# A change to a kernel

A Trainium2 kernel in raw Bass. Each change is traced through the code before it is run; then its result is given, and at the end why.

## The inputs

From the reference program:

~~~python
kernel_name = 'mk_decoder_postln_d1_seqx_r4_99ec3c'
~~~

The reference program's inputs, by name, type and shape:

~~~text
x: float32 [4, 1024, 256]
ctx_768: float32 [4, 64, 192]
mask_BxS2_bf1: bool [4, 64]
L0_attn_norm1_w: float32 [256]
L0_attn_norm2_w: float32 [256]
L0_attn_in_proj_w: float32 [1024, 256]
L0_attn_in_proj_b: float32 [1024]
L0_attn_conv_w: float32 [512, 1, 4]
L0_attn_conv_b: float32 [512]
L0_attn_x_proj_w: float32 [96, 512]
L0_attn_dt_proj_w: float32 [512, 64]
L0_attn_dt_proj_b: float32 [512]
L0_attn_A_log: float32 [512, 16]
L0_attn_D_ssm: float32 [512]
L0_attn_out_proj_w: float32 [256, 512]
L0_attn_out_proj_b: float32 [256]
L0_attn_proj_write_w: float32 [256, 256]
L0_attn_proj_read_w: float32 [256, 256]
L0_attn_decay: float32 []
L0_xattn_Wq: float32 [256, 256]
L0_xattn_Wk: float32 [192, 256]
L0_xattn_Wv: float32 [192, 256]
L0_xattn_Wo: float32 [256, 256]
L0_ffn_Wg: float32 [256, 8]
L0_ffn_bg: float32 [8]
L0_ffn_W1: float32 [8, 256, 1024]
L0_ffn_b1: float32 [8, 1024]
L0_ffn_W2: float32 [8, 1024, 256]
L0_ffn_b2: float32 [8, 256]
L0_ffn_gamma: float32 [256]
L0_ffn_beta: float32 [256]
~~~

## The kernel

This version passes the check below. Parts that the changes do not touch are left out, as marked.

~~~python
from contextlib import ExitStack
import numpy as np
import concourse.bass as bass
from concourse import mybir
ALU = mybir.AluOpType
ACT = mybir.ActivationFunctionType
AX = mybir.AxisListType
F32 = mybir.dt.float32
I32 = mybir.dt.int32
U32 = mybir.dt.uint32
U8 = mybir.dt.uint8
P = 128
# ... lines 13 to 18 left out
RING = 4
BANK = 512
def offsets(stages):
    at, first = 0, {}
    for name, count in stages:
        first[name] = at
        at += count
    return first, at
def decoder_layer(nc, x, ctxT, ctx_mask, norm1_w, norm2_w, in_wT, in_b, conv_w, conv_b, xp_wT, dt_wT, dt_b,
                  A_log, D_ssm, out_wT, out_b, write_wT, read_wT, decay, Wq, Wk, Wv, Wo,
                  Wg, bg, W1, b1, W2, b2, gamma, beta, out):
    B, T, D = x.shape
    DI = out_wT.shape[0]
    NS = A_log.shape[2]
    R = dt_wT.shape[0]
    TAPS = conv_w.shape[2]
    CD, M = ctxT.shape[1], ctxT.shape[2]
    HEADS = 16
    HD = D // HEADS
    E = Wg.shape[1]
    HID = W1.shape[2]
    TT = T // P
    KD = D // P
    KI = DI // P
    HALF = T // 2
    JT = HALF // P
    KH = HID // P
    CH = B * T // BANK
    NT = B * T // P
    CP = CD // 2
    VW = HD + 1
# ... lines 50 to 55 left out
    MEM_S = [(i, h) for i in range(TT) for h in range(2) if (h + 1) * JT > i]
# ... lines 57 to 67 left out
    def bank_a(stage, j):
        return (OFF_A[stage] + j) % RING
# ... lines 70 to 77 stand in the diff
        def sem(name):
            return ctx.enter_context(nc.semaphore(name))
# ... lines 80 to 85 stand in the diff
        out_w_sb = sb("out_w_sb", [P, KI, D])
        xp_w_sb = sb("xp_w_sb", [P, KI, R + 2 * NS])
        dt_w_sb = sb("dt_w_sb", [R, DI])
        write_w_sb = sb("write_w_sb", [P, KD, D])
        read_w_sb = sb("read_w_sb", [P, KD, D])
# ... lines 91 to 122 left out
        def carve(n):
            at[0] += n
            assert at[0] <= WORDS, at
            return arena[:, at[0] - n:at[0]]
        xin = carve(TT * D).rearrange("p (t d) -> p t d", d=D)
        x1 = carve(TT * D).rearrange("p (t d) -> p t d", d=D)
        base = carve(TT * D).rearrange("p (t d) -> p t d", d=D)
# ... lines 130 to 163 left out
        attT = h_flat[:, KD * T:2 * KD * T].rearrange("p (k t) -> p k t", k=KD)
        prob = da_flat[:, 0:2 * 2 * BANK].rearrange("p (u n c) -> p u n c", u=2, n=2)
        probT = da_flat[:, 2 * 2 * BANK:4 * 2 * BANK].rearrange("p (u n c) -> p u n c", u=2, n=2)
        att = pre_flat[:, 0:2 * D].rearrange("p (u d) -> p u d", u=2)
        kblk = pre_flat[:, 1024:1024 + KD * 8 * M].rearrange("p (k h m) -> p k h m", k=KD, h=8)
# ... lines 169 to 194 stand in the diff
        beta_sb = sb("beta_sb", [P, D])
# ... lines 196 to 201 stand in the diff
        wv_sb = gate[0:CP, 2, 0:2 * D].rearrange("p (c d) -> p c d", c=2)
        w_loaded = sem("w_loaded")
        x_loaded = sem("x_loaded")
        act_full, act_drained = sem("act_full"), sem("act_drained")
        dve_full, dve_drained = sem("dve_full"), sem("dve_drained")
        consts_step = sem("consts_step")
        consts_ready = sem("consts_ready")
# ... lines 209 to 234 left out
        ln_done = sem("ln_done")
        blocks_ready = sem("blocks_ready")
# ... lines 237 to 256 stand in the diff
        def unit(b, m, s, half):
            return b * (2 * UNITS) + s * 2 + (m * UNITS + half)
        def score_job(t, n):
# ... lines 260 to 270 stand in the diff
            (out_w_sb[:, :, :], out_wT.rearrange("(k p) f -> p k f", p=P)),
            (xp_w_sb[:, :, :], xp_wT.rearrange("(k p) f -> p k f", p=P)),
            (dt_w_sb[:, :], dt_wT),
            (write_w_sb[:, :, :], write_wT.rearrange("(k p) f -> p k f", p=P)),
            (read_w_sb[:, :, :], read_wT.rearrange("(k p) f -> p k f", p=P)),
# ... lines 276 to 285 left out
            (out_b_sb[:, :], out_b.rearrange("(a n) -> a n", a=1).broadcast_to([P, D])),
            (lng[:, 0:1], decay.rearrange("(a n) -> a n", a=1).broadcast_to([P, 1])),
            (mask_u8[:, :, :], ctx_mask.rearrange("(a b) m -> a b m", a=1)),
            (wk_sb[:, :, :], Wk.rearrange("(c p) f -> p c f", p=CP)),
# ... lines 290 to 302 stand in the diff
            sp.dma_start(xin, x[0].rearrange("(t p) d -> p t d", p=P)).then_inc(x_loaded, 16)
            for dst, src in loads:
                sp.dma_start(dst, src).then_inc(w_loaded, 16)
# ... lines 306 to 330 stand in the diff
                sp.dma_start(out_v[:, q * TT:(q + 1) * TT, :], acc[:, q * TT:(q + 1) * TT, :]).then_inc(stored, 16)
# ... lines 332 to 350 stand in the diff
                               base=M - 1, pattern=[[0, 1]], channel_multiplier=-1).then_inc(consts_ready, 1)
            pool.affine_select(out=pairmask[:, 1:2], in_=pairmask[:, 1:2], compare_op=ALU.is_ge, fill=0.0,
                               base=-M, pattern=[[0, 1]], channel_multiplier=1).then_inc(consts_ready, 1)
            pool.wait_ge(act_setup, 5)
            pool.affine_select(out=strip[:, :], in_=strip[:, :], compare_op=ALU.is_ge, fill=0.0, base=-1,
                               pattern=[[1, T]], channel_multiplier=-1).then_inc(consts_ready, 1)
            pool.sem_inc(g_ready, JT + 1)
            with pool.Fori(0, B) as b:
                for m in range(2):
# ... lines 360 to 375 left out
                    with pool.Fori(0, NS) as s:
                        for half in range(2):
# ... lines 378 to 381 left out
                            for j in range(JT):
                                pool.tensor_scalar(g[:, half, j, :], uT[:, half * JT + j, :], bcol[:, half, j:j + 1],
                                                   1.0, ALU.mult, ALU.mult).then_inc(g_ready, 1)
                pool.wait_ge(dve_drained, job_d(b, "mo1", TT // 2) + RING)
                pool.wait_ge(sum01, b + 1)
                pool.tensor_tensor(base[:, :, :], base[:, :, :], o2[:, :, :], ALU.add).then_inc(base_ready, 1)
# ... lines 388 to 393 stand in the diff
            act.wait_ge(eps_ready, 2)
# ... lines 395 to 400 left out
            act.activation(lng[:, 3:4], lng[:, 2:3], ACT.Ln, bias=1.0).then_inc(act_setup, 1)
            act.wait_ge(dve_setup, 4)
            act.activation(strip[:, :], strip[:, :], ACT.Exp, scale=lng[:, 5:6]).then_inc(act_setup, 1)
            def drain(job, bank, dst, width=BANK, func=ACT.Copy, **kw):
                act.wait_ge(act_full, job + 1)
                act.activation(dst, psA[:, bank, 0:width], func, **kw).then_inc(act_drained, 1)
# ... lines 407 to 474 left out
            with act.Fori(0, B) as b:
# ... lines 476 to 488 left out
                def rest_of(t):
                    for n in range(2):
                        drain(job_a(b, "probs", 3 * t + n), bank_a("probs", 3 * t + n), probT[:, t % 2, n, :])
                    act.wait_ge(act_full, job_a(b, "probs", 3 * t + 2) + 1)
                    act.activation(attT[:, :, t * P:(t + 1) * P], psA[:, bank_a("probs", 3 * t + 2), 0:KD * P]
                                   .rearrange("p (k t) -> p k t", k=KD), ACT.Copy).then_inc(act_drained, 1)
# ... lines 495 to 499 left out
                root_of(rt[:, :], aggr[:, :, 1], 1.0, (ln_stats, b * (4 * TT) + 4 * TT))
# ... lines 501 to 524 stand in the diff
        def _(pe):
            def claim_a(job):
                pe.wait_ge(act_drained, job + 1)
            def claim_d(job):
                pe.wait_ge(dve_drained, job + 1)
            def turn(b, stage, src):
                for j in range(2 * KD):
                    k, half = j // 2, j % 2
                    claim_a(job_a(b, stage, j))
                    for t in range(JT):
                        mm = pe.transpose(psA[:, bank_a(stage, j), t * P:(t + 1) * P],
                                          src[:, half * JT + t, k * P:(k + 1) * P], ident[:, :])
                    mm.then_inc(act_full, 1)
            def product(out_ap, pairs):
                for i, (lhs, rhs) in enumerate(pairs):
                    mm = pe.matmul(out_ap, lhs, rhs, start=i == 0, stop=i == len(pairs) - 1)
                return mm
            def token_rows(bank, ps, t0, lhs, rhs, tiles):
                for r in range(2):
                    mm = product(ps[:, bank, r * D:(r + 1) * D],
# ... lines 545 to 551 stand in the diff
                    .then_inc(dve_full, 1)
            for j in range(B // 2):
                claim_d(KD + j)
                for r in range(2):
                    mm = product(psD[:, KD + j, r * D:(r + 1) * D],
                                 [(ctx_sb[:, c, 2 * j + r, :], wv_sb[:, c, :]) for c in range(2)])
                mm.then_inc(dve_full, 1)
            def mamba(b, m):
# ... lines 560 to 562 left out
                pe.wait_ge(act_drained, job_a(b, f"xnT{m}", 2 * KD) + RING)
# ... lines 564 to 575 left out
                for j in range(2):
                    claim_a(job_a(b, f"bc{m}", j))
                    for t in range(JT):
                        mm = product(psA[:, bank_a(f"bc{m}", j), t * 2 * NS:(t + 1) * 2 * NS],
# ... lines 580 to 637 left out
            with pe.Fori(0, B) as b:
# ... lines 639 to 687 left out
                def weigh(t):
                    for n in range(2):
                        pe.wait_ge(expo, b * (2 * TT) + (2 * t + n + 1))
                        claim_a(job_a(b, "probs", 3 * t + n))
                        for q in range(4):
                            mm = pe.transpose(psA[:, bank_a("probs", 3 * t + n), q * P:(q + 1) * P],
# ... lines 694 to 697 left out
                    for q in range(HEADS // 2):
                        mm = pe.matmul(psD[:, bank_d("score", out_job(t)), q * 2 * VW:(q + 1) * 2 * VW],
# ... lines 700 to 702 left out
                def turn_heads(t):
                    pe.wait_ge(dve_drained, job_d(b, "score", out_job(t)) + 1 + RING)
                    claim_a(job_a(b, "probs", 3 * t + 2))
                    for k in range(KD):
                        mm = pe.transpose(psA[:, bank_a("probs", 3 * t + 2), k * P:(k + 1) * P],
# ... lines 708 to 716 left out
                for j in range(TT // 2):
                    claim_d(job_d(b, "wo", j))
                    token_rows(bank_d("wo", j), psD, 2 * j, attT, wo_sb, KD).then_inc(dve_full, 1)
            pe.wait_ge(x2_loaded, 16)
            for j in range(KD * CH):
                k, c = j % KD, j // KD
                claim_a(END_A + j)
                for t in range(4):
                    mm = pe.transpose(psA[:, j % RING, t * P:(t + 1) * P], x2[:, 4 * c + t, k * P:(k + 1) * P], ident[:, :])
                mm.then_inc(act_full, 1)
            pe.wait_ge(act_drained, END_A + KD * CH + RING)
            for j in range(4):
                claim_d(END_D + j)
                for t in range(8):
# ... lines 731 to 773 stand in the diff
            dve.sem_inc(scanned, KI + 1)
# ... lines 775 to 781 stand in the diff
            dve.tensor_scalar(lng[:, 4:5], lng[:, 0:1], -1.0, 0.0, ALU.mult, ALU.max).then_inc(dve_setup, 1)
            dve.wait_ge(act_setup, 4)
            dve.tensor_scalar(negA[:, :, :], alog_sb[:, :, :], -1.0, None, ALU.mult).then_inc(dve_setup, 1)
            dve.wait_ge(dve_setup, 3)
# ... lines 786 to 792 stand in the diff
            for j in range(B // 2):
                dve.wait_ge(dve_full, KD + j + 1)
                dve.tensor_copy(vdup[:, 2 * j:2 * j + 2, :].rearrange("p b d -> p (b d)"), psD[:, KD + j, :])\
                   .then_inc(dve_drained, 1)
            def mamba(b, m):
# ... lines 798 to 801 left out
                dve.reciprocal(rs[:, :], rt[:, :]).then_inc(inverse, 1)
# ... lines 803 to 905 left out
            with dve.Fori(0, B) as b:
# ... lines 907 to 934 left out
                def less_max(t):
                    for n in range(2):
                        j = score_job(t, n)
                        bank = psD[:, bank_d("score", j), :].rearrange("p (h m) -> p h m", h=8)
# ... lines 939 to 946 left out
                def normalise(t):
                    bank = psD[:, bank_d("score", out_job(t)), 0:HEADS * VW].rearrange("p (h d) -> p h d", h=HEADS)
# ... lines 949 to 961 left out
                for j in range(TT // 2):
                    dve.wait_ge(dve_full, job_d(b, "wo", j) + 1)
                    dve.tensor_tensor(base[:, 2 * j:2 * j + 2, :].rearrange("p t d -> p (t d)"),
                                      psD[:, bank_d("wo", j), :],
                                      xa[:, 2 * j:2 * j + 2, :].rearrange("p t d -> p (t d)"), ALU.add)\
                       .then_inc(dve_drained, 1)
                dve.wait_ge(dve_drained, job_d(b, "wo", TT // 2) + RING)
                layer_norm(b, 1, base, x2_out)
            for j in range(4):
                dve.wait_ge(dve_full, END_D + j + 1)
                dve.tensor_tensor(logit[:, 8 * j:8 * j + 8, :], psD[:, (END_D + j) % RING, 0:8 * E]
# ... lines 973 to 1027 stand in the diff
                n += 1
                ins.then_inc(fin_step, 1)
            def norm(q, r):
                for t in range(TT):
                    fin(dve.bn_stats(fstats[:, q % 2, t, :], acc[:, q * TT + t, :]))
                dve.wait_ge(fin_step, n)
# ... lines 1034 to 1036 left out
                fin(dve.reciprocal(frt[:, q % 2, r, :], frt[:, q % 2, r, :]))
                dve.wait_ge(fin_step, n)
                for t in range(TT):
                    fin(dve.tensor_scalar(acc[:, q * TT + t, :], acc[:, q * TT + t, :], faggr[:, q % 2, t, 0:1],
                                          frt[:, q % 2, r, t:t + 1], ALU.subtract, ALU.mult))
# ... lines 1042 to 1047 stand in the diff
                fin(dve.tensor_tensor(rows, rows, beta_sb[:, :].unsqueeze(1).broadcast_to([P, TT, D]), ALU.add))
                dve.wait_ge(fin_step, n)
                fin(dve.tensor_tensor(rows, rows, x2[:, q * TT:(q + 1) * TT, :], ALU.add))
                dve.wait_ge(fin_step, n)
                norm(q, 1)
                assert n == FIN_PER * (q + 1)
def _layouts(np, a):
    def vec(v):
        return v.reshape(-1, 128).T
    def rows(v):
        return v.reshape(v.shape[0] // 128, 128, -1).transpose(1, 0, 2)
    return {
# ... lines 1060 to 1063 left out
        "xp_wT": a["L0_attn_x_proj_w"].T, "dt_wT": a["L0_attn_dt_proj_w"].T, "dt_b": vec(a["L0_attn_dt_proj_b"]),
        "A_log": rows(a["L0_attn_A_log"]), "D_ssm": vec(a["L0_attn_D_ssm"]),
        "out_wT": a["L0_attn_out_proj_w"].T, "out_b": a["L0_attn_out_proj_b"],
        "write_wT": a["L0_attn_proj_write_w"].T, "read_wT": a["L0_attn_proj_read_w"].T,
# ... lines 1068 to 1074 stand in the diff
    import numpy as _np
    import concourse.bacc as _bacc
# ... lines 1077 to 1089 left out
~~~

## The check

Each version is built for the chip and then run in the instruction-level simulator with its race detector on. The run must end, and the outputs must be finite and agree with the reference within bounds. A version can fail by a data race, a semaphore race, a deadlock, NaN or inf, wrong values, a read of memory that it has not written, or a refusal by the build. The simulator fills memory that was never written with NaN and refuses most reads of bytes that still belong to an earlier tile.

## Change 1, to the kernel above

~~~diff
--- before.py
+++ after.py
@@ -70,8 +70,8 @@
     def bank_d(stage, j):
         return (OFF_D[stage] + j) % RING
     END_A, END_D = B * PER_A, SETUP_D + B * PER_D
-    OFF_FA, PRE_FA = offsets([("x2T", KD * CH), ("combT", NT // 4)])
-    OFF_FD, PRE_FD = offsets([("logits", 4), ("b2", NT // 2)])
+    TILES = 2 * B * T // P + E
+    STEPS = B * T // P
     with ExitStack() as ctx:
         def sb(name, shape, dt=F32):
             return ctx.enter_context(nc.sbuf_tensor(name, shape, dt))
@@ -80,6 +80,8 @@
         psA = ctx.enter_context(nc.psum_tensor("psA", [P, RING, BANK], F32))
         psD = ctx.enter_context(nc.psum_tensor("psD", [P, RING, BANK], F32))
         x2_dram = nc.dram_tensor("x2_dram", (NT, P, D), F32, kind="Internal").ap()
+        xs_dram = nc.dram_tensor("xs_dram", ((TILES + 1) * P, D), F32, kind="Internal").ap()
+        ys_dram = nc.dram_tensor("ys_dram", (TILES * P, D), F32, kind="Internal").ap()
         ident = sb("ident", [P, P])
         ones = sb("ones", [P, P])
         in_w_sb = sb("in_w_sb", [P, KD, 2 * DI])
@@ -169,26 +171,38 @@
         vblk = pre_flat[:, 2048:2048 + HEADS * VW].rearrange("p (q r d) -> p q r d", r=2, d=VW)
         at[0] = 0
         x2 = carve(NT * D).rearrange("p (t d) -> p t d", d=D)
-        acc = carve(NT * D).rearrange("p (t d) -> p t d", d=D)
-        x2T = carve(NT * D).rearrange("p (k t) -> p k t", k=KD)
+        ys = carve(TILES * D).rearrange("p (t d) -> p t d", d=D)
+        ys_flat = ys.rearrange("p t d -> p (t d)")
+        tile_in = carve(D)
+        x2T = ys_flat[:, 0:NT * D].rearrange("p (k t) -> p k t", k=KD)
+        picked = ys_flat[:, 0:2 * NT * D].rearrange("p (r t d) -> p r t d", r=2, d=D)
         w1_sb = carve(2 * KD * HID).rearrange("p (u k f) -> p u k f", u=2, k=KD)
-        w2_flat = carve(2 * KH * D)
-        w2_sb = w2_flat.rearrange("p (u k f) -> p u k f", u=2, k=KH)
-        hT_flat = carve(KH * BANK)
-        hT = hT_flat.rearrange("p (k t) -> p k t", k=KH)
-        combT = hT_flat[0:E, 0:NT * P]
+        w2_sb = carve(2 * KH * D).rearrange("p (u k f) -> p u k f", u=2, k=KH)
+        b1_sb = carve(2 * HID).rearrange("p (u f) -> p u f", u=2)
+        b2_sb = carve(2 * D).rearrange("p (u f) -> p u f", u=2)
+        hid = carve(HID)
+        act_hid = carve(HID)
+        hidT = carve(HID).rearrange("p (k t) -> p k t", k=KH)
+        tileT = carve(KD * P).rearrange("p (k t) -> p k t", k=KD)
         small = in_w_sb[:, :, :].rearrange("p k f -> p (k f)")
-        logit = small[:, 0:NT * E].rearrange("p (t e) -> p t e", e=E)
-        top = small[:, NT * E:2 * NT * E].rearrange("p (t e) -> p t e", e=E)
-        topi = small[:, 2 * NT * E:3 * NT * E].bitcast(U32).rearrange("p (t e) -> p t e", e=E)
-        comb = small[:, 3 * NT * E:4 * NT * E].rearrange("p (t e) -> p t e", e=E)
-        hot = small[:, 4 * NT * E:5 * NT * E].rearrange("p (t e) -> p t e", e=E)
-        topf = small[:, 5 * NT * E:6 * NT * E].rearrange("p (t e) -> p t e", e=E)
-        rest = small[:, 6 * NT * E:7 * NT * E].rearrange("p (k t) -> p k t", k=8)
+        small2 = out_w_sb[:, :, :].rearrange("p k f -> p (k f)")
+        def by_expert(words, n):
+            return words[:, n * NT * E:(n + 1) * NT * E].rearrange("p (t e) -> p t e", e=E)
+        logit, top, topf, sel1, sel2, sel, cum = (by_expert(small, n) for n in range(7))
+        topi = by_expert(small, 7).bitcast(U32)
+        place, total, weighed = (by_expert(small2, n) for n in range(3))
+        rest = small2[:, 3 * NT * E:4 * NT * E].rearrange("p (k t) -> p k t", k=8)
+        over = write_w_sb[:, 0, :].rearrange("p (e j) -> p e j", e=E)
+        steps = write_w_sb[:, 1, :].rearrange("p (e j) -> p e j", e=E)
+        steps_i = read_w_sb[:, 1, :].bitcast(I32).rearrange("p (e j) -> p e j", e=E)
+        count = read_w_sb[:, 0, 0:E]
+        ends = read_w_sb[:, 0, E:2 * E]
+        firsts = read_w_sb[:, 0, 2 * E:3 * E]
+        bound = sb("bound", [P, E + 1], I32)
+        slot = sb("slot", [P, 2, NT], U32)
+        below = sb("below", [P, P])
         wg_sb = sb("wg_sb", [P, KD, E])
         bg_sb = sb("bg_sb", [P, E])
-        b1_sb = sb("b1_sb", [P, E, KH])
-        b2_sb = sb("b2_sb", [E, D])
         expert_id = sb("expert_id", [P, E])
         expert_i = sb("expert_i", [P, E], I32)
         gamma_sb = sb("gamma_sb", [P, D])
@@ -196,6 +210,8 @@
         fstats = sb("fstats", [P, 2, TT, 6])
         faggr = sb("faggr", [P, 2, TT, 2])
         frt = sb("frt", [P, 2, 2, TT])
+        zeros = sb("zeros", [P, 4 * D])
+        acc = picked[:, 0]
         iota_i = base[:, 0:T // D, :].rearrange("p t d -> p (t d)").bitcast(I32)
         ctx_sb = gate[0:CP, 0, 0:2 * B * 2 * M].rearrange("p (c b m) -> p c b m", c=2, b=B)
         wk_sb = gate[0:CP, 1, 0:2 * D].rearrange("p (c d) -> p c d", c=2)
@@ -237,20 +253,35 @@
         score_max = sem("score_max")
         expo = sem("expo")
         sum_inv = sem("sum_inv")
-        mix_ready = sem("mix_ready")
         route_step = sem("route_step")
-        w1_loaded = [sem("w1_loaded0"), sem("w1_loaded1")]
-        w2_loaded = [sem("w2_loaded0"), sem("w2_loaded1")]
+        gap_exp = sem("gap_exp")
+        routed = sem("routed")
+        steps_ready = sem("steps_ready")
+        xs_zeroed = sem("xs_zeroed")
+        xs_sorted = sem("xs_sorted")
+        xs_loaded = sem("xs_loaded")
+        w_ready = [sem("w_ready0"), sem("w_ready1")]
+        tileT_full = sem("tileT_full")
+        tileT_ready = sem("tileT_ready")
+        hid_full = sem("hid_full")
+        hid_ready = sem("hid_ready")
+        gelu_ready = sem("gelu_ready")
+        turn_full = sem("turn_full")
+        hidT_ready = sem("hidT_ready")
+        y_full = sem("y_full")
+        y_ready = sem("y_ready")
+        y_stored = sem("y_stored")
+        picked_in = [sem(f"picked_in{q}") for q in range(B)]
         x2_stored = sem("x2_stored")
         x2_loaded = sem("x2_loaded")
         eps_ready = sem("eps_ready")
         expert_ready = sem("expert_ready")
-        gap_exp = sem("gap_exp")
         fin_step = sem("fin_step")
         fin_root = sem("fin_root")
         fin_pool = sem("fin_pool")
         stored = sem("stored")
         waits_passed = sem("waits_passed")
+        CONSTS = 10
         UNITS = 2 * NS
         def alone(engine):
             engine.sem_inc(waits_passed, 1)
@@ -260,11 +291,10 @@
             return n if t == 0 else 3 * t - 1 + n
         def out_job(t):
             return 3 * t + 4 if t + 1 < TT else 3 * TT - 1
-        ROUTE_TOP = 2 * NT
-        ROUTE_DIFF = ROUTE_TOP + 2
-        ROUTE_ALL = ROUTE_DIFF + 5
+        GAP_STEP = NT + 1
+        SEL_STEP = GAP_STEP + NT + 4
         FIN_NORM = 3 * TT + 1
-        FIN_PER = 2 * FIN_NORM + 3
+        FIN_PER = TT + TT + 2 * FIN_NORM + 3
         block = ctx.enter_context(nc.Block())
         loads = [
             (in_w_sb[:, :, :], in_wT.rearrange("(k p) f -> p k f", p=P)),
@@ -290,13 +320,20 @@
             (wv_sb[:, :, :], Wv.rearrange("(c p) f -> p c f", p=CP)),
             (wg_sb[:, :, :], Wg.rearrange("(k p) f -> p k f", p=P)),
             (bg_sb[:, :], bg.rearrange("(a n) -> a n", a=1).broadcast_to([P, E])),
-            (b2_sb[:, :], b2),
             (gamma_sb[:, :], gamma.rearrange("(a n) -> a n", a=1).broadcast_to([P, D])),
             (beta_sb[:, :], beta.rearrange("(a n) -> a n", a=1).broadcast_to([P, D])),
-            (b1_sb[:, :, :], b1),
         ] + [(ctx_sb[:, :, b, r * M:(r + 1) * M], ctxT[b].rearrange("(c p) m -> p c m", p=CP))
              for b in range(B) for r in range(2)]
         LOADED = 16 * len(loads)
+        def load_expert(engine, e, r):
+            one = bass.ds(e, 1)
+            engine.dma_start(w1_sb[:, r, :, :], W1[one].rearrange("a (k p) f -> p (a k) f", p=P)).then_inc(w_ready[r], 16)
+            engine.dma_start(w2_sb[:, r, :, :], W2[one].rearrange("a (k p) f -> p (a k) f", p=P)).then_inc(w_ready[r], 16)
+            engine.dma_start(b1_sb[:, r, :], b1[one, :].broadcast_to([P, HID])).then_inc(w_ready[r], 16)
+            engine.dma_start(b2_sb[:, r, :], b2[one, :].broadcast_to([P, D])).then_inc(w_ready[r], 16)
+        def expert_tiles(engine, e):
+            return (engine.value_load(bound[0:1, bass.ds(e, 1)], min_val=0, max_val=TILES - 1),
+                    engine.value_load(bound[0:1, bass.ds(e + 1, 1)], min_val=1, max_val=TILES))
         @block.sync
         def _(sp):
             sp.sem_inc(x2_stored, 16)
@@ -306,25 +343,30 @@
             def keep_x2(b):
                 sp.wait_ge(ln_done, b * (2 * TT) + 2 * TT)
                 sp.dma_start(x2_dram[bass.ds(b * TT, TT)].rearrange("t p d -> p t d"), x2_out).then_inc(x2_stored, 16)
+            sp.wait_ge(consts_ready, 1)
+            rows = xs_dram.rearrange("(p r) d -> p (r d)", p=P)
+            for c in range(-(-(TILES + 1) // 4)):
+                lo, hi = c * 4 * D, min((c + 1) * 4 * D, (TILES + 1) * D)
+                sp.dma_start(rows[:, lo:hi], zeros[:, 0:hi - lo]).then_inc(xs_zeroed, 16)
             with sp.Fori(0, B - 1) as b:
                 sp.wait_ge(sum01, b + 1)
                 sp.dma_start(xin, x[bass.ds(b + 1, 1)].rearrange("a (t p) d -> p (a t) d", p=P))\
                   .then_inc(x_loaded, 16)
                 keep_x2(b)
             keep_x2(B - 1)
-            for e in range(2):
-                sp.dma_start(w1_sb[:, e, :, :], W1[e].rearrange("(k p) f -> p k f", p=P)).then_inc(w1_loaded[e], 16)
-                sp.dma_start(w2_sb[:, e, :, :], W2[e].rearrange("(k p) f -> p k f", p=P)).then_inc(w2_loaded[e], 16)
             sp.wait_ge(x2_stored, 16 * B + 16)
             sp.dma_start(x2, x2_dram.rearrange("t p d -> p t d")).then_inc(x2_loaded, 16)
-            with sp.Fori(1, E // 2) as pair:
-                for r in range(2):
-                    e = pair * 2
-                    sp.wait_ge(dve_full, e * (CH * 2) + (END_D + PRE_FD + (r - 1) * CH * 2))
-                    sp.dma_start(w1_sb[:, r, :, :], W1[bass.ds(e + r, 1)].rearrange("a (k p) f -> p (a k) f", p=P))\
-                      .then_inc(w1_loaded[r], 16)
-                    sp.dma_start(w2_sb[:, r, :, :], W2[bass.ds(e + r, 1)].rearrange("a (k p) f -> p (a k) f", p=P))\
-                      .then_inc(w2_loaded[r], 16)
+            for e in range(2):
+                load_expert(sp, e, e)
+            sp.wait_ge(xs_sorted, 16 * 2 * NT)
+            sp.wait_ge(routed, 1)
+            sp.dma_start(tile_in, xs_dram[0:P, :]).then_inc(xs_loaded, 16)
+            tiles = sp.value_load(bound[0:1, E:E + 1], min_val=E, max_val=TILES)
+            with sp.Fori(0, tiles) as i:
+                sp.wait_ge(tileT_full, i + 2)
+                sp.wait_ge(xs_loaded, i * 16 + 16)
+                alone(sp)
+                sp.dma_start(tile_in, xs_dram[bass.ds(i * P + P, P), :]).then_inc(xs_loaded, 16)
             out_v = out.rearrange("b (t p) d -> p (b t) d", p=P)
             for q in range(B):
                 sp.wait_ge(fin_step, FIN_PER * (q + 1))
@@ -332,19 +374,22 @@
             sp.wait_ge(stored, 16 * B)
         @block.gpsimd
         def _(pool):
-            step = 0
+            pool.memset(zeros[:, :], 0.0).then_inc(consts_ready, 1)
             pool.memset(ident[:, :], 0.0).then_inc(consts_step, 1)
             pool.memset(ones[:, :], 1.0).then_inc(consts_ready, 1)
             pool.memset(headmask[:, :], 1.0 / float(HD) ** 0.5).then_inc(consts_step, 1)
             pool.memset(pairmask[:, :], 1.0).then_inc(consts_step, 1)
+            pool.memset(below[:, :], 1.0).then_inc(consts_step, 1)
             pool.iota(iota_i, pattern=[[1, T]], base=-1, channel_multiplier=-1).then_inc(consts_ready, 1)
             pool.iota(expert_i[:, :], pattern=[[1, E]], base=0, channel_multiplier=0).then_inc(consts_ready, 1)
-            pool.wait_ge(consts_step, 3)
+            pool.wait_ge(consts_step, 4)
+            pool.affine_select(out=below[:, :], in_=below[:, :], compare_op=ALU.is_ge, fill=0.0, base=-1,
+                               pattern=[[1, P]], channel_multiplier=-1).then_inc(consts_ready, 1)
             pool.affine_select(out=ident[:, :], in_=ident[:, :], compare_op=ALU.not_equal, fill=1.0, base=0,
                                pattern=[[-1, P]], channel_multiplier=1).then_inc(consts_ready, 1)
             pool.affine_select(out=headmask[:, :], in_=headmask[:, :], compare_op=ALU.is_ge, fill=0.0, base=0,
                                pattern=[[-HD, 8]], channel_multiplier=1).then_inc(consts_step, 1)
-            pool.wait_ge(consts_step, 4)
+            pool.wait_ge(consts_step, 5)
             pool.affine_select(out=headmask[:, :], in_=headmask[:, :], compare_op=ALU.is_ge, fill=0.0, base=HD - 1,
                                pattern=[[HD, 8]], channel_multiplier=-1).then_inc(consts_ready, 1)
             pool.affine_select(out=pairmask[:, 0:1], in_=pairmask[:, 0:1], compare_op=ALU.is_ge, fill=0.0,
@@ -388,6 +433,36 @@
                 pool.wait_ge(base_ready, b * 2 + 1)
                 alone(pool)
                 pool.tensor_scalar(base[:, :, :], base[:, :, :], SHRINK, 1.0, ALU.mult, ALU.mult).then_inc(base_ready, 1)
+            pool.iota(steps_i, pattern=[[0, E], [P, STEPS]], base=0, channel_multiplier=0).then_inc(steps_ready, 1)
+            pool.wait_ge(xs_zeroed, 16 * -(-(TILES + 1) // 4))
+            pool.wait_ge(x2_loaded, 16)
+            pool.wait_ge(routed, 1)
+            for r in range(2):
+                for t in range(NT):
+                    pool.indirect_dma_start(xs_dram, bass.IndirectOffsetOnAxis(slot[:, r, t:t + 1], 0), x2[:, t, :], None)\
+                        .then_inc(xs_sorted, 16)
+            def keep_results(e):
+                first, end = expert_tiles(pool, e)
+                with pool.Fori(first, end) as i:
+                    pool.wait_ge(y_ready, i + 2)
+                    alone(pool)
+                    pool.dma_start(ys_dram[bass.ds(i * P, P), :], ys[:, bass.ds(i, 1), :].rearrange("p o d -> p (o d)"))\
+                        .then_inc(y_stored, 16)
+                return end
+            with pool.Fori(0, E // 2 - 1) as pair:
+                for r in range(2):
+                    end = keep_results(pair * 2 + r)
+                    pool.wait_ge(y_ready, end + 1)
+                    alone(pool)
+                    load_expert(pool, pair * 2 + (r + 2), r)
+            for e in range(E - 2, E):
+                tiles = keep_results(e)
+            pool.wait_ge(y_stored, tiles * 16)
+            alone(pool)
+            for t in range(NT):
+                for r in range(2):
+                    pool.indirect_dma_start(picked[:, r, t, :], None, ys_dram, bass.IndirectOffsetOnAxis(slot[:, r, t:t + 1], 0))\
+                        .then_inc(picked_in[t // TT], 16)
         @block.scalar
         def _(act):
             act.sem_inc(act_drained, RING)
@@ -501,24 +576,27 @@
             for j in range(KD * CH):
                 k, c = j % KD, j // KD
                 drain(END_A + j, j % RING, x2T[:, k, c * BANK:(c + 1) * BANK])
-            act.wait_ge(route_step, ROUTE_DIFF)
+            act.wait_ge(route_step, GAP_STEP)
             act.activation(rest[:, 1, :], rest[:, 0, :], ACT.Exp).then_inc(gap_exp, 1)
-            for j in range(NT // 4):
-                n = END_A + OFF_FA["combT"] + j
-                act.wait_ge(act_full, n + 1)
-                act.activation(combT[:, j * BANK:(j + 1) * BANK], psA[0:E, n % RING, :], ACT.Copy).then_inc(act_drained, 1)
-            act.wait_ge(dve_full, END_D + PRE_FD)
-            with act.Fori(0, E) as e:
-                with act.Fori(0, CH) as c:
-                    job = (e * CH + c) * KH + (END_A + PRE_FA)
-                    act.wait_ge(dve_full, (e * CH + c) * 2 + (END_D + PRE_FD))
-                    for k in range(KH):
-                        act.wait_ge(act_full, job + (k + 1))
-                        act.activation(hT[:, k, :], psA[:, k % RING, :], ACT.Gelu, bias=b1_sb[:, bass.ds(e, 1), k]
-                                       ).then_inc(act_drained, 1)
+            act.sem_inc(tileT_ready, 1)
+            def tile_turned(i):
+                act.wait_ge(tileT_full, i + 2)
+                act.activation(tileT, psA[:, 0, 0:KD * P].rearrange("p (k t) -> p k t", k=KD), ACT.Copy)\
+                   .then_inc(tileT_ready, 1)
+            tile_turned(0)
+            act.wait_ge(routed, 1)
+            with act.Fori(0, E // 2) as pair:
+                for r in range(2):
+                    first, end = expert_tiles(act, pair * 2 + r)
+                    with act.Fori(first, end) as i:
+                        for n in range(2):
+                            act.wait_ge(hid_ready, i * 2 + (n + 3))
+                            act.activation(act_hid[:, n * BANK:(n + 1) * BANK], hid[:, n * BANK:(n + 1) * BANK], ACT.Gelu)\
+                               .then_inc(gelu_ready, 1)
+                        tile_turned(i + 1)
             for q in range(B):
                 for r in range(2):
-                    act.wait_ge(fin_step, FIN_PER * q + r * (FIN_NORM + 3) + 2 * TT)
+                    act.wait_ge(fin_step, FIN_PER * q + 2 * TT + r * (FIN_NORM + 3) + 2 * TT)
                     act.activation(frt[:, q % 2, r, :], faggr[:, q % 2, :, 1], ACT.Sqrt, bias=eps_sb[:, 0:1])\
                        .then_inc(fin_root, 1)
         @block.tensor
@@ -545,7 +623,7 @@
                                  [(lhs[:, k, (t0 + r) * P:(t0 + r + 1) * P], rhs[:, k, :]) for k in range(tiles)])
                 return mm
             pe.wait_ge(w_loaded, LOADED)
-            pe.wait_ge(consts_ready, 8)
+            pe.wait_ge(consts_ready, CONSTS)
             for m in range(KD):
                 claim_d(m)
                 product(psD[:, m, 0:B * M].rearrange("p (b m) -> p b m", b=B), [(wk_sb[:, c, m * P:(m + 1) * P], ctx_sb[:, c, :, 0:M]) for c in range(2)])\
@@ -731,43 +809,47 @@
                     mm = product(psD[:, (END_D + j) % RING, t * E:(t + 1) * E],
                                  [(x2T[:, k, (8 * j + t) * P:(8 * j + t + 1) * P], wg_sb[:, k, :]) for k in range(KD)])
                 mm.then_inc(dve_full, 1)
-            pe.wait_ge(route_step, ROUTE_ALL)
-            for j in range(NT // 4):
-                n = END_A + OFF_FA["combT"] + j
-                claim_a(n)
-                for t in range(4):
-                    mm = pe.transpose(psA[0:E, n % RING, t * P:(t + 1) * P], comb[:, 4 * j + t, :], ident[:, :])
-                mm.then_inc(act_full, 1)
-            pe.wait_ge(act_drained, END_A + PRE_FA + RING)
-            for j in range(NT // 2):
-                n = END_D + OFF_FD["b2"] + j
-                claim_d(n)
-                for r in range(2):
-                    mm = pe.matmul(psD[:, n % RING, r * D:(r + 1) * D], combT[:, (2 * j + r) * P:(2 * j + r + 1) * P],
-                                   b2_sb[:, :], start=True, stop=True)
-                mm.then_inc(dve_full, 1)
+            pe.wait_ge(route_step, SEL_STEP)
+            for j, lhs in enumerate((below, ones)):
+                claim_d(END_D + 4 + j)
+                pe.matmul(psD[:, (END_D + 4 + j) % RING, 0:NT * E], lhs[:, :], sel.rearrange("p t e -> p (t e)"),
+                          start=True, stop=True).then_inc(dve_full, 1)
+            def turn_tile(i):
+                pe.wait_ge(xs_loaded, i * 16 + 16)
+                pe.wait_ge(tileT_ready, i + 1)
+                for k in range(KD):
+                    mm = pe.transpose(psA[:, 0, k * P:(k + 1) * P],
+                                      tile_in[:, k * P:(k + 1) * P], ident[:, :])
+                mm.then_inc(tileT_full, 1)
+            pe.sem_inc(tileT_full, 1)
+            pe.wait_ge(dve_drained, END_D + 6 + RING)
+            pe.wait_ge(act_drained, END_A + KD * CH + RING)
+            turn_tile(0)
             with pe.Fori(0, E // 2) as pair:
                 for r in range(2):
-                    e = pair * 2 + r
-                    pe.wait_ge(w1_loaded[r], pair * 16 + 16)
-                    pe.wait_ge(w2_loaded[r], pair * 16 + 16)
+                    first, end = expert_tiles(pe, pair * 2 + r)
+                    pe.wait_ge(w_ready[r], pair * 64 + 64)
                     alone(pe)
-                    with pe.Fori(0, CH // 2) as c2:
-                        for q in range(2):
-                            chunk = e * CH + (c2 * 2 + q)
-                            job = chunk * KH + (END_A + PRE_FA)
-                            for k in range(KH):
-                                claim_a(job + k)
-                                mm = product(psA[:, k % RING, :],
-                                             [(w1_sb[:, r, i, k * P:(k + 1) * P], x2T[:, i, bass.ds((c2 * 2 + q) * BANK, BANK)])
-                                              for i in range(KD)])
-                                mm.then_inc(act_full, 1)
-                            pe.wait_ge(act_drained, job + (KH + RING))
-                            for j in range(2):
-                                n = chunk * 2 + (END_D + PRE_FD + j)
-                                claim_d(n)
-                                token_rows((END_D + PRE_FD + 2 * q + j) % RING, psD, 2 * j, hT, w2_sb[:, r], KH)\
-                                    .then_inc(dve_full, 1)
+                    with pe.Fori(first, end) as i:
+                        pe.wait_ge(tileT_ready, i + 2)
+                        for n in range(2):
+                            pe.wait_ge(hid_ready, i * 2 + (n + 1))
+                            product(psD[:, n, :], [(tileT[:, k, :], w1_sb[:, r, k, n * BANK:(n + 1) * BANK])
+                                                   for k in range(KD)]).then_inc(hid_full, 1)
+                        turn_tile(i + 1)
+                        pe.wait_ge(y_ready, i + 1)
+                        for n in range(2):
+                            pe.wait_ge(gelu_ready, i * 2 + (n + 1))
+                            pe.wait_ge(hidT_ready, i * 2 + (n + 1))
+                            for k in range(4):
+                                mm = pe.transpose(psA[:, 1 + n, k * P:(k + 1) * P],
+                                                  act_hid[:, (4 * n + k) * P:(4 * n + k + 1) * P], ident[:, :])
+                            mm.then_inc(turn_full, 1)
+                            pe.wait_ge(hidT_ready, i * 2 + (n + 3))
+                            for k in range(4 * n, 4 * n + 4):
+                                mm = pe.matmul(psD[:, 2, 0:D], hidT[:, k, :], w2_sb[:, r, k, :],
+                                               start=k == 0, stop=k == KH - 1)
+                        mm.then_inc(y_full, 1)
         @block.vector
         def _(dve):
             dve.sem_inc(dve_drained, RING)
@@ -775,7 +857,7 @@
             dve.sem_inc(summed, JT + 1)
             dve.memset(eps_sb[:, 0:1], EPS).then_inc(eps_ready, 1)
             dve.memset(eps_sb[:, 1:2], EPS * SHRINK ** 2).then_inc(eps_ready, 1)
-            dve.wait_ge(consts_ready, 3)
+            dve.wait_ge(consts_ready, 4)
             dve.tensor_scalar(strip[:, :], iota_i, 0.0, None, ALU.max).then_inc(dve_setup, 1)
             dve.tensor_copy(expert_id[:, :], expert_i[:, :]).then_inc(expert_ready, 1)
             dve.wait_ge(w_loaded, LOADED)
@@ -786,7 +868,7 @@
             dve.tensor_scalar(lng[:, 5:6], lng[:, 4:5], lng[:, 3:4], -1.0, ALU.add, ALU.mult).then_inc(dve_setup, 1)
             dve.tensor_scalar(mask_row[:, :, :], mask_u8[:, :, :], -1.0, -MASKED, ALU.add, ALU.mult).then_inc(dve_setup, 1)
             dve.wait_ge(expert_ready, 1)
-            dve.wait_ge(consts_ready, 8)
+            dve.wait_ge(consts_ready, CONSTS)
             for m in range(KD):
                 dve.wait_ge(dve_full, m + 1)
                 dve.tensor_copy(kT[:, m, :, :].rearrange("p b m -> p (b m)"), psD[:, m, 0:B * M]).then_inc(dve_drained, 1)
@@ -973,55 +1055,75 @@
                                   .rearrange("p (t e) -> p t e", e=E),
                                   bg_sb[:, :].unsqueeze(1).broadcast_to([P, 8, E]), ALU.add).then_inc(dve_drained, 1)
             dve.wait_ge(dve_drained, END_D + 4 + RING)
+            route = 0
+            def link(ins, wait=True):
+                nonlocal route
+                route += 1
+                ins.then_inc(route_step, 1)
+                if wait:
+                    dve.wait_ge(route_step, route)
             for t in range(NT):
-                dve.max(top[:, t, :], logit[:, t, :]).then_inc(route_step, 1)
+                link(dve.max(top[:, t, :], logit[:, t, :]), wait=t == NT - 1)
+            link(dve.tensor_tensor(rest[:, 0, :], top[:, :, 1], top[:, :, 0], ALU.subtract), wait=False)
+            assert route == GAP_STEP
             for t in range(NT):
-                dve.wait_ge(route_step, NT)
-                dve.max_index(topi[:, t, :], top[:, t, :], logit[:, t, :]).then_inc(route_step, 1)
-            dve.wait_ge(route_step, ROUTE_TOP)
-            dve.tensor_copy(topf[:, :, 0:2], topi[:, :, 0:2]).then_inc(route_step, 1)
-            dve.tensor_tensor(rest[:, 0, :], top[:, :, 1], top[:, :, 0], ALU.subtract).then_inc(route_step, 1)
+                link(dve.max_index(topi[:, t, :], top[:, t, :], logit[:, t, :]), wait=t == NT - 1)
+            link(dve.tensor_copy(topf[:, :, 0:2], topi[:, :, 0:2]))
+            for r, dst in enumerate((sel1, sel2)):
+                link(dve.tensor_tensor(dst, topf[:, :, r:r + 1].broadcast_to([P, NT, E]),
+                                       expert_id[:, :].unsqueeze(1).broadcast_to([P, NT, E]), ALU.is_equal))
+            link(dve.tensor_tensor(sel, sel1, sel2, ALU.add))
+            assert route == SEL_STEP
             dve.wait_ge(gap_exp, 1)
-            dve.tensor_scalar(rest[:, 2, :], rest[:, 1, :], 1.0, None, ALU.add).then_inc(route_step, 1)
-            dve.wait_ge(route_step, ROUTE_DIFF + 1)
-            dve.reciprocal(rest[:, 3, :], rest[:, 2, :]).then_inc(route_step, 1)
-            dve.wait_ge(route_step, ROUTE_DIFF + 2)
-            dve.tensor_tensor(rest[:, 4, :], rest[:, 1, :], rest[:, 3, :], ALU.mult).then_inc(mix_ready, 1)
-            for r in range(2):
-                dst = comb if r == 0 else hot
-                dve.tensor_tensor(dst[:, :, :], topf[:, :, r:r + 1].broadcast_to([P, NT, E]),
-                                  expert_id[:, :].unsqueeze(1).broadcast_to([P, NT, E]), ALU.is_equal)\
-                   .then_inc(mix_ready, 1)
-            dve.wait_ge(mix_ready, 3)
-            dve.tensor_tensor(comb[:, :, :], comb[:, :, :], rest[:, 3, :].unsqueeze(2).broadcast_to([P, NT, E]),
-                              ALU.mult).then_inc(route_step, 1)
-            dve.tensor_tensor(hot[:, :, :], hot[:, :, :], rest[:, 4, :].unsqueeze(2).broadcast_to([P, NT, E]),
-                              ALU.mult).then_inc(route_step, 1)
-            dve.wait_ge(route_step, ROUTE_DIFF + 4)
-            dve.tensor_tensor(comb[:, :, :], comb[:, :, :], hot[:, :, :], ALU.add).then_inc(route_step, 1)
-            for j in range(NT // 2):
-                n = END_D + OFF_FD["b2"] + j
-                dve.wait_ge(dve_full, n + 1)
-                dve.tensor_tensor(acc[:, 2 * j:2 * j + 2, :].rearrange("p t d -> p (t d)"), psD[:, n % RING, :],
-                                  x2[:, 2 * j:2 * j + 2, :].rearrange("p t d -> p (t d)"), ALU.add).then_inc(dve_drained, 1)
-            dve.wait_ge(dve_drained, END_D + PRE_FD + RING)
-            with dve.Fori(0, E) as e:
-                with dve.Fori(0, CH // 2) as c2:
-                    for q in range(2):
-                        for j in range(2):
-                            n = (e * CH + c2 * 2) * 2 + (END_D + PRE_FD + 2 * q + j)
-                            dve.wait_ge(dve_full, n + 1)
-                            dve.wait_ge(dve_drained, n + 1)
-                            bank = psD[:, (END_D + PRE_FD + 2 * q + j) % RING, :]
-                            for r in range(2):
-                                t = c2 * 8 + (4 * q + 2 * j + r)
-                                last = dve.scalar_tensor_tensor(
-                                    acc[:, bass.ds(t, 1), :].rearrange("p o d -> p (o d)"), bank[:, r * D:(r + 1) * D],
-                                    comb[:, bass.ds(t, 1), bass.ds(e, 1)].rearrange("p o q -> p (o q)"),
-                                    acc[:, bass.ds(t, 1), :].rearrange("p o d -> p (o d)"),
-                                    op0=ALU.mult, op1=ALU.add)
-                            last.then_inc(dve_drained, 1)
-            dve.wait_ge(dve_drained, END_D + PRE_FD + E * CH * 2 + RING)
+            link(dve.tensor_scalar(rest[:, 2, :], rest[:, 1, :], 1.0, None, ALU.add))
+            link(dve.reciprocal(rest[:, 3, :], rest[:, 2, :]))
+            link(dve.tensor_tensor(rest[:, 4, :], rest[:, 1, :], rest[:, 3, :], ALU.mult))
+            dve.wait_ge(steps_ready, 1)
+            link(dve.tensor_copy(steps, steps_i))
+            for j, dst in enumerate((place, total)):
+                dve.wait_ge(dve_full, END_D + 5 + j)
+                dve.tensor_copy(dst.rearrange("p t e -> p (t e)"), psD[:, (END_D + 4 + j) % RING, 0:NT * E])\
+                   .then_inc(dve_drained, 1)
+            dve.wait_ge(dve_drained, END_D + 6 + RING)
+            for e in range(E):
+                link(dve.tensor_tensor_scan(cum[:, :, e], ones[:, 0:NT], total[:, :, e], 0.0, ALU.mult, ALU.add),
+                     wait=e == E - 1)
+            link(dve.tensor_tensor(place, place, cum, ALU.add))
+            link(dve.tensor_tensor(place, place, total, ALU.subtract))
+            link(dve.tensor_tensor(over, cum[:, NT - 1, :].unsqueeze(2).broadcast_to([P, E, STEPS]), steps, ALU.is_gt))
+            link(dve.tensor_reduce(count, over, AX.X, ALU.add))
+            link(dve.tensor_scalar(count, count, 1.0, None, ALU.max))
+            link(dve.tensor_tensor_scan(ends, ones[:, 0:E], count, 0.0, ALU.mult, ALU.add))
+            link(dve.tensor_tensor(firsts, ends, count, ALU.subtract))
+            link(dve.tensor_copy(bound[:, 0:E], firsts), wait=False)
+            link(dve.tensor_copy(bound[:, E:E + 1], ends[:, E - 1:E]), wait=False)
+            link(dve.tensor_scalar(firsts, firsts, float(P), None, ALU.mult))
+            link(dve.tensor_tensor(place, place, firsts.unsqueeze(1).broadcast_to([P, NT, E]), ALU.add))
+            for r, which in enumerate((sel1, sel2)):
+                link(dve.tensor_tensor(weighed, which, place, ALU.mult))
+                link(dve.tensor_reduce(rest[:, 5 + r, :], weighed, AX.X, ALU.add))
+            dve.tensor_copy(slot[:, :, :], rest[:, 5:7, :]).then_inc(routed, 1)
+            dve.sem_inc(hid_ready, 2)
+            dve.sem_inc(hidT_ready, 2)
+            dve.sem_inc(y_ready, 1)
+            dve.wait_ge(routed, 1)
+            with dve.Fori(0, E // 2) as pair:
+                for r in range(2):
+                    first, end = expert_tiles(dve, pair * 2 + r)
+                    dve.wait_ge(w_ready[r], pair * 64 + 64)
+                    alone(dve)
+                    with dve.Fori(first, end) as i:
+                        for n in range(2):
+                            dve.wait_ge(hid_full, i * 2 + (n + 1))
+                            dve.tensor_tensor(hid[:, n * BANK:(n + 1) * BANK], psD[:, n, :],
+                                              b1_sb[:, r, n * BANK:(n + 1) * BANK], ALU.add).then_inc(hid_ready, 1)
+                        for n in range(2):
+                            dve.wait_ge(turn_full, i * 2 + (n + 1))
+                            dve.tensor_copy(hidT[:, 4 * n:4 * n + 4, :].rearrange("p k t -> p (k t)"), psA[:, 1 + n, :])\
+                               .then_inc(hidT_ready, 1)
+                        dve.wait_ge(y_full, i + 1)
+                        dve.tensor_tensor(ys[:, bass.ds(i, 1), :].rearrange("p o d -> p (o d)"), psD[:, 2, 0:D],
+                                          b2_sb[:, r, :], ALU.add).then_inc(y_ready, 1)
             n = 0
             def fin(ins):
                 nonlocal n
@@ -1042,6 +1144,12 @@
                 dve.wait_ge(fin_step, n)
             for q in range(B):
                 rows = acc[:, q * TT:(q + 1) * TT, :]
+                dve.wait_ge(picked_in[q], 2 * TT * 16)
+                for r in range(2):
+                    for t in range(q * TT, (q + 1) * TT):
+                        fin(dve.scalar_tensor_tensor(acc[:, t, :], picked[:, r, t, :], rest[:, 3 + r, t:t + 1],
+                                                     (x2 if r == 0 else acc)[:, t, :], op0=ALU.mult, op1=ALU.add))
+                    dve.wait_ge(fin_step, n)
                 norm(q, 0)
                 fin(dve.tensor_tensor(rows, rows, gamma_sb[:, :].unsqueeze(1).broadcast_to([P, TT, D]), ALU.mult))
                 dve.wait_ge(fin_step, n)
@@ -1068,7 +1176,7 @@
         "decay": a["L0_attn_decay"].reshape(1),
         "Wq": a["L0_xattn_Wq"], "Wk": a["L0_xattn_Wk"], "Wv": a["L0_xattn_Wv"], "Wo": a["L0_xattn_Wo"],
         "Wg": a["L0_ffn_Wg"], "bg": a["L0_ffn_bg"], "W1": a["L0_ffn_W1"],
-        "b1": a["L0_ffn_b1"].reshape(8, 8, 128).transpose(2, 0, 1),
+        "b1": a["L0_ffn_b1"],
         "W2": a["L0_ffn_W2"], "b2": a["L0_ffn_b2"], "gamma": a["L0_ffn_gamma"], "beta": a["L0_ffn_beta"],
     }
 def kernel(**inputs):
~~~

### Trace

1. Hunks in order:
   - Constants: the `OFF_FA`/`OFF_FD` stages give way to `TILES` and `STEPS`.
   - DRAM: `xs_dram` and `ys_dram` are added.
   - Arena: `ys`, `tile_in`, `b1_sb`, `b2_sb`, `hid`, `act_hid`, `hidT` and `tileT` are carved. `x2T`, `picked` and `acc` alias `ys`.
   - Routing scratch lies in `in_w_sb`, `out_w_sb`, `write_w_sb` and `read_w_sb`.
   - New semaphores, `CONSTS = 10`, `FIN_PER` and the load list.
   - SP zeroes `xs_dram` and streams tiles. Pool scatters, stores, reloads experts and gathers.
   - ACT, PE and DVE get a tile loop per expert. The final sum and the `b1` layout change.

2. Sizes. `r*D` halves of a 512-word bank give D=256, KD=2. The four logit jobs of eight tiles give NT=32. The `b1` reshape gives E=8, HID=1024, KH=8. `psD[:, KD + j]` for B//2 jobs fits B=4, TT=8. So TILES=72 and STEPS=32. `small` needs 8·256=2048 words. `small2` needs 1024, and `over` and `steps` need 256 each, matching one `write_w_sb` row. The arena adds to 8192+18432+256+4096+4096+2048+512+3·1024+256=40960 words, against 36864 before. `WORDS` is in left-out lines, so that assertion cannot be checked.

3. Constants. `consts_ready` comes from zeros, ones, two iotas, below, ident, headmask, two pairmask selects and strip: 10. DVE's wait of 4 covers zeros, ones and both iotas; the selects follow them in the Pool queue. `consts_step` reaches 4 from ident, headmask, pairmask and below, and 5 after the headmask select. SP's wait of 1 names the first Pool memset, that of `zeros`. These counts agree.

4. Routing counts. 32 `max` steps plus the gap give 33 = GAP_STEP. 32 `max_index`, one copy, two equals and one add give 69 = SEL_STEP = 33+32+4. Is a result read on DVE before it lands? The `wait=False` cases are independent of the next instruction, and the last of each run waits for the total. The two `bound` copies are covered by the following waiting `link`, before `routed`.

5. Slot arithmetic. `below` keeps 1 where f-p-1>=0, so `below.T @ sel` counts earlier partitions. `ones` gives per-tile totals, and the scan makes `cum`. `place+cum-total` is an exclusive rank. `over` counts s in 0..31 with cum > 128s, which is the ceiling, and 4096 tokens give 32. Maxima of 1 keep every expert loop nonempty. The sum of counts is at most 72. Adding `firsts*128` gives unique slots, which the scatter needs, because the Trainium skill's page on DMA bandwidth and descriptors says repeated destinations keep one writer. `rest[:, 5:7]` fits `slot`.

6. Who last read the reused weight buffers? DVE writes `small2` after logit jobs that follow every PE product of the batches. `steps_i` is different: Pool writes `read_w_sb[:, 1]` after its last batch, having waited on `job_d(b, "mo1", TT // 2) + RING` and `sum01`. Where PE last reads `read_w_sb` is in left-out lines. The printed waits suggest it lies earlier, but do not show it.

7. DRAM sorting. The zero fill has ceil(73/4)=19 DMAs, the last 256 words wide. Pool waits for 304. The 64 scatters follow `x2_loaded` and `routed`, and SP waits for 1024 before its first read. Zero padding makes unused rows finite. The scatters among themselves hit disjoint rows.

8. SP tile stream. Trip 0 waits `tileT_full` 2 (initial 1 plus turn 0) and `xs_loaded` 16, then overwrites `tile_in` with tile 1. Middle trip 30 waits 32 and 496. The last trip, 71 at most, loads rows 9216..9343, which is inside 73·128=9344. PE's `turn_tile(i + 1)` consumes that extra load. Only one DMA on `xs_loaded` is in flight.

9. PE/ACT/DVE loop, i=0. `tileT_ready` 2 comes from the initial 1 plus ACT's copy. Products wait `hid_ready` 1 and 2 (initial 2) and write psD 0 and 1. DVE raises it to 3 and 4; ACT waits 3 and 4. Gelu gives 1 and 2; PE turns into psA 1 and 2. `hidT_ready` 3 and 4 release the y matmuls into psD 2. For i=1 the product waits of 3 and 4 are exactly the drains of banks 0 and 1, the turn waits of 3 and 4 the drains of psA 1 and 2, and `y_ready` 2 the drain of psD 2. Trip 71 has the same offsets.

10. Does ACT overwrite `tileT` while PE still multiplies from it? `turn_tile(i + 1)` is issued after both products, and matmuls complete in program order by the Trainium skill's page on matmul and the clock gate, so `tileT_full` implies the reads ended. `hid`: DVE's next write needs `hid_full` of i+1, issued after PE waited both gelus. `act_hid` and `hidT` close through the same PE order.

11. Interleaved accumulation: the y chain sits in psD bank 2 while transposes clear bits only in psA banks, so the partial sum survives. psA 0 is read by ACT while PE works in 1 and 2; no shared bank.

12. Expert reload. Pool waits `y_ready` end+1, meaning y(end-1) landed, so w1, w2, b1 and b2 of slot r are finished. The four DMAs give 64, and users wait pair·64+64. Three pairs load experts 2..7. PE cannot pass expert 2 until Pool reloads, and Pool needs only expert 0's results: no cycle.

13. Gather. `y_stored` tiles·16 is a full total, so both `ys_dram` and the SBUF `ys` under `picked` are free. Each `picked_in[q]` receives 16 DMAs, 256, as DVE waits. `acc` is updated in place, with `fin_step` waits between r=0 and r=1. Steps per q: 16+25+3+25=69=FIN_PER; ACT's thresholds shift by 2·TT correctly. Weights `rest[:, 3]` and `rest[:, 4]` match choices one and two, and b2 is weighted with them.

14. Operands: Pool touches no PSUM. Each DVE operation has at most one PSUM tensor. Gelu reads SBUF. PE value loads follow `xs_loaded`, itself after `routed`.

15. Weighing: no printed line yields a fault. The open points are the arena limit, the `read_w_sb` reuse and how the unordered scatters into one DRAM tensor are judged. The riskiest new access is the gather into `picked` over `ys`, closed by `pool.wait_ge(y_stored, tiles * 16)`. The forecast is a pass.

Verdict before the run: it passes the check (chance of passing: 77 in 100).

### Result

The version failed with a data race.

~~~text
RaceCondition: Single-core race (core 0)
READ(read_w_sb) without proper synchronization with prior op WRITE(read_w_sb) which is Pool instruction #1069, but this READ is only synchronized with Pool instructions through #1066.
Prior Instruction I-353 :  PL Iota out=[dt.int32@read_w_sb_set+256:[[512, 128], [1, 256]]] pattern=[[0, 8], [128, 32]] base=0 channel_multiplier=0  update:S[steps_ready]++1
Current Instruction I-3485 :  PE Matmult out=[dt.float32@psD_set:[[2048, 128], [1, 256]]] in=[dt.float32@read_w_sb_set+256:[[512, 128], [1, 256]], dt.float32@arena_set+29710:[[41100, 128], [1, 128]]] start_tensor_calc=False stop_tensor_calc=True tile_size=(128, 128) tile_position=(0, 0) 
~~~

## Trying a fix

The message sets Pool's iota I-353, the write of `steps_i` over `read_w_sb[:, 1]`, against PE matmul I-3485, which reads the same 256 words as the k=1 weights. PE's sync reaches Pool #1066, the iota is #1069. After the last batch, Pool's `mo1`, `sum01` and `base_ready` waits do not cover this PE read, so the iota can land first; the stage is left out, likely the memory read after `mo1`. The added `pool.iota(steps_i, ...)` line, placed ahead of any further wait, sets it off. Trace step 6 left this open. The iota needs an order after PE's last batch. `x2_loaded` supplies it through `x2_stored`, `ln_done` and the `wo` jobs. The other reused weight buffers are first written after logit jobs.

~~~diff
--- before.py
+++ after.py
@@ -434,7 +434,7 @@
                 alone(pool)
                 pool.tensor_scalar(base[:, :, :], base[:, :, :], SHRINK, 1.0, ALU.mult, ALU.mult).then_inc(base_ready, 1)
-            pool.iota(steps_i, pattern=[[0, E], [P, STEPS]], base=0, channel_multiplier=0).then_inc(steps_ready, 1)
             pool.wait_ge(xs_zeroed, 16 * -(-(TILES + 1) // 4))
             pool.wait_ge(x2_loaded, 16)
+            pool.iota(steps_i, pattern=[[0, E], [P, STEPS]], base=0, channel_multiplier=0).then_inc(steps_ready, 1)
             pool.wait_ge(routed, 1)
             for r in range(2):
~~~

`x2_loaded` reaches 16 only after the last `keep_x2`, whose `ln_done` count follows every `wo` product, so PE's reads of `read_w_sb` have ended. The iota still precedes Pool's wait on `routed`, and neither wait ahead of it needs DVE's routing, so no cycle forms. No count or space changes. The remaining risk is a fault hidden so far: the scatters into one DRAM tensor or the runtime-bounded tile loops, none of which the failed run is known to have reached. Chance of passing: 80 in 100.

The patched version stopped with an error in the simulator.

~~~text
RuntimeError: Attempt to update semaphore #146 w_ready0 in software dma but it must start at 0 and instead its value is 64
~~~

### A second try, on top of the first

The first fault is gone, and another that it hid now shows. The message says a software DMA updates `w_ready0` while it holds 64, where such a semaphore must start at 0. SP's `load_expert(sp, e, e)` puts four DMAs of 16 on `w_ready[0]`, which makes 64. Pool's `load_expert(pool, pair * 2 + (r + 2), r)` then increments it, and a DMA issued from the POOL queue is a software DMA. The added SP loop with the shared `w_ready` brings this about; `w_ready[1]` has the same slip. A repair can keep one kind of DMA on each semaphore. Issuing the first loads from Pool, after `x2_loaded`, keeps every `pair * 64 + 64`. The other semaphores that Pool's DMAs raise, `xs_sorted`, `y_stored` and `picked_in`, belong to Pool alone.

~~~diff
--- before.py
+++ after.py
@@ -357,6 +357,4 @@
             sp.wait_ge(x2_stored, 16 * B + 16)
             sp.dma_start(x2, x2_dram.rearrange("t p d -> p t d")).then_inc(x2_loaded, 16)
-            for e in range(2):
-                load_expert(sp, e, e)
             sp.wait_ge(xs_sorted, 16 * 2 * NT)
             sp.wait_ge(routed, 1)
@@ -437,4 +435,6 @@
             pool.wait_ge(x2_loaded, 16)
             pool.iota(steps_i, pattern=[[0, E], [P, STEPS]], base=0, channel_multiplier=0).then_inc(steps_ready, 1)
+            for e in range(2):
+                load_expert(pool, e, e)
             pool.wait_ge(routed, 1)
             for r in range(2):
~~~

Both `w_ready` semaphores are at 0 when Pool's first DMA uses them, and only Pool raises them afterwards, in full groups of 64 that PE and DVE wait for. `x2_loaded` follows the last batch, so the arena under the weights is free, and no wait of Pool's there depends on PE's expert loop. The risk lies in what the stop may still hide: the rest of the tile loops, the gather over `ys` and the final sums. The counts traced for them agree. Chance of passing: 77 in 100.

The patched version passed the check.

The pass confirms both steps together: the iota after `x2_loaded`, and `w_ready` raised by Pool's DMAs alone. The move of the loads was not tested alone, and the patched version was not run on a chip. The patch cures both faults and keeps the change. The iota now also waits for `xs_zeroed`, which it does not need, and SP no longer shares the weight loads. The first try's placing of the read after `mo1` guesses at left-out lines.

## Why change 1 failed

The Trainium skill states that the engines run in parallel and synchronize only through semaphores. A borrowed buffer therefore needs an order after the last read by every other engine. Before the change no printed Pool line wrote `read_w_sb`, so PE's reads of it needed no such order in Pool. A chip would be harmed too: integer bits could replace weights (not run).

The second rule comes from the message of the first try: a semaphore that a software DMA raises must be 0 when the first software DMA updates it. The message does not ask this of SP's DMAs: `sp.sem_inc(x2_stored, 16)` comes before the first DMA on `x2_stored`, and the check passes with it. Before the change SP alone raised the weight semaphores `w1_loaded` and `w2_loaded`, and Pool loaded no expert.

The trace in hindsight. Step 6 stood on the fault and left it. It wrote of the last read of `read_w_sb`: "The printed waits suggest it lies earlier, but do not show it." Nothing printed suggested that. The "mo1" wait counts DVE drains only up to the end of that stage, and the printed code runs "score", "probs" and "wo" work after the mamba passes. An iota with no shown order after PE's last use should have been the leading suspicion.

Step 12 added up the 64 on `w_ready` and the cycle of waits, but did not ask which engines issue the DMAs. SP issued the first loads and Pool the later ones, which was the second fault.

Step 15 listed the reuse as an open point, yet said "no printed line yields a fault", called the gather over `ys` the riskiest access and forecast a pass.

Step 2's open arena limit is answered. The message shows a row of 41100 words, which holds the recounted 40960. The unordered scatters, also left open in step 15, remain in the patched version, and the check accepted them. The counts of steps 3, 4, 8, 9 and 13 hold on a recount.

To carry over. When a change reuses a weight buffer as scratch, find for the first new write a wait on its own engine that follows the last read by every other engine. A wait on an earlier stage's drain does not supply it. For each DMA semaphore, also list which engines issue its DMAs: one that Pool's DMAs raise must be 0 at Pool's first.
